# A change to a kernel

A Trainium2 kernel in raw Bass. Each change is traced through the code before it is run; then its result is given, and at the end why.

## The inputs

From the reference program:

~~~python
kernel_name = 'mk_audio_tower_d1_tok_audfeat256_r4_e2315c'
~~~

The reference program's inputs, by name, type and shape:

~~~text
x: float32 [32, 375, 64]
L0_tok_score_proj: float32 [64, 1]
L0_attn_qkv_w: float32 [192, 64]
L0_attn_qkv_b: float32 [192]
L0_attn_proj_w: float32 [64, 64]
L0_attn_proj_b: float32 [64]
L0_attn_logit_scale: float32 [8]
L0_attn_mlp1_w: float32 [96, 2]
L0_attn_mlp1_b: float32 [96]
L0_attn_mlp2_w: float32 [8, 96]
L0_attn_mlp2_b: float32 [8]
L0_ffn_gamma: float32 [64]
L0_ffn_beta: float32 [64]
L0_ffn_Wr: float32 [64, 8]
L0_ffn_br: float32 [8]
L0_ffn_W1: float32 [8, 64, 128]
L0_ffn_b1: float32 [8, 128]
L0_ffn_W2: float32 [8, 128, 64]
L0_ffn_b2: float32 [8, 64]
~~~

## The kernel

This version passes the check below. Parts that the changes do not touch are left out, as marked.

~~~python
import concourse.bass as bass
from concourse import mybir
from contextlib import ExitStack
B, N, C = 32, 375, 64
NSEL = N // 2
H, D = 8, 8
E, HID = 8, 128
META = 96
HALF = (NSEL + 1) // 2
LQ = 2 * HALF
REST = NSEL - HALF
TP, TC = 125, 3
REL = LQ + NSEL - 1
KSCALE = 16.0
WSCALE = 64.0
QW = 32
NCH, CB = 8, 4
CT = 2 * CB
EPS = 1e-5
MAGIC = float(0x5F3759DF)
class Batch:
    def __init__(self, pair, rest):
        self.pair, self.rest = pair, rest
    def __add__(self, d):
        return Batch(self.pair, self.rest + d)
    @property
    def n(self):
        return 2 * self.pair + self.rest
    @property
    def buf(self):
        return self.rest % 2
    @property
    def turn(self):
        return self.pair + self.rest // 2
    def within(self, count):
        return not isinstance(self.pair, int) or 0 <= self.n < count
def passed(eng, sem, value):
    if not isinstance(value, int) or value > 0:
        eng.wait_ge(sem, value)
def held(eng, sem, value, spare):
    passed(eng, sem, value)
    eng.sem_inc(spare, 1)
def audio_tower(nc, x, score_proj, qkv_w, qkv_b, proj_w, proj_b, logit_scale, mlp1_w, mlp1_b,
                mlp2_w, mlp2_b, gamma, beta, Wr, br, W1, b1, W2, b2, rel_log, out):
    f32, f16, i32 = mybir.dt.float32, mybir.dt.float16, mybir.dt.int32
    ALU, ACT, AX = mybir.AluOpType, mybir.ActivationFunctionType, mybir.AxisListType
    bias_dram = nc.dram_tensor("bias_scratch", (3, H, HALF, REL), f16, kind="Internal").ap()
    ctx = ExitStack()
    with ctx:
        def sb(name, shape, dt=f32):
            return ctx.enter_context(nc.sbuf_tensor(name, shape, dt))
        def ps(name, banks):
            return ctx.enter_context(nc.psum_tensor(name, [128, 512 * banks], f32))
        def sem(name):
            return ctx.enter_context(nc.semaphore(name))
        ident = sb("ident", [128, 128])
        ident16 = sb("ident16", [128, 128], f16)
        before = sb("before", [TP, TC, N])
# ... lines 59 to 61 left out
        wscore = sb("wscore", [TP, C])
        w_qkv = sb("w_qkv", [C + 1, 3 * C])
# ... lines 64 to 82 left out
        X = sb("X", [TP, 2, TC, C + 1])
        prod = sb("prod", [TP, TC, C])
# ... lines 85 to 91 left out
        mv = sb("mv", [HALF, 2, 2, 2])
        xn = sb("xn", [HALF, 2, C])
        xnT = sb("xnT", [C + 1, LQ])
        qkv = sb("qkv", [HALF, 2, 2, 3 * C])
        sq = sb("sq", [HALF, 2, 2 * C])
        nv = sb("nv", [HALF, 4 * H + 2])
        ni = sb("ni", [HALF, 4 * H + 2], i32)
        ny = sb("ny", [HALF, 4 * H + 2])
# ... lines 100 to 106 left out
        V = sb("V", [128, 2, 2, H, QW])
        P = sb("P", [128, 4, 4, LQ])
# ... lines 109 to 156 left out
        MA = ps("MA", 1)
        MB = ps("MB", 1)
        MA16 = MA[:, :].bitcast(f16)
        MC = s2[:, 1024:1536]
# ... lines 161 to 170 left out
        S = {n: sem(n) for n in names}
        (c_wscore, c_qkvw, c_qkvb, c_projw, c_projb, c_ls, c_rel, c_mlp, c_moe, c_moeb, const_pool, const_dve, const_act,
         const_pe, bias_stored, bias_loaded, score, ranks_row, rank_done, onehot_done, gathered,
         sel_out, gate_steps, xn_done, xnT_ready, xnT_out, qkv_ready, qkv_out,
         norm_steps, newton_done, stack_dve, stack_hi, max_clear, t1_ready, t1_out, v_done,
         s1_ready, neg_max, t2_ready, t2_out, s2_ready, exp_done, pv_done, oT_out, to_ready,
         on_done, onT_ready, onT_out, pr_ready, h_done, n_stat, n_pool, n_hi, xsT_ready, xsT_out,
         lg_ready, gates, th_done, h_ready, gelu_done, y_ready, y_dve, out_done0,
         out_done1) = [S[n] for n in names]
        x_loaded = [sem("x_loaded0"), sem("x_loaded1")]
        spare = sem("spare")
        out_done = [out_done0, out_done1]
        x_v = x.rearrange("b (p c) f -> b p c f", c=TC)
        FIRST, LAST = 2, B - 6
        def steps(eng, step):
            for t in range(-6, FIRST):
                step(Batch(0, t))
            with eng.Fori(FIRST // 2, LAST // 2) as k:
                step(Batch(k, 0))
                step(Batch(k, 1))
            for t in range(LAST, B + 1):
                step(Batch(0, t))
        def chunk_steps(eng, step):
            for c in range(-2, 2):
                step(Batch(0, c))
            with eng.Fori(1, (NCH - 2) // 2) as k:
                step(Batch(k, 0))
                step(Batch(k, 1))
            for c in range(NCH - 2, NCH):
                step(Batch(0, c))
        block = ctx.enter_context(nc.Block())
        @block.sync
        def _(sp):
            def load_x(b):
                passed(sp, gathered, b.n - 1)
                sp.dma_start(X[:, b.buf, :, 0:C], x_v[b.n, :, :, :]).then_inc(x_loaded[b.buf], 16)
            sp.dma_start(wscore[:, :], score_proj.rearrange("f o -> o f").broadcast_to([TP, C])).then_inc(c_wscore, 16)
            load_x(Batch(0, 0))
            load_x(Batch(0, 1))
# ... lines 210 to 222 left out
            def store(c):
                if not c.within(NCH):
                    return
                sp.wait_ge(y_dve, 24 * (c.n + 1))
                for half, rows in ((0, HALF), (1, REST)):
                    dst = out[bass.ds(c.n * CB, CB), half * HALF:half * HALF + rows, :].rearrange("b p f -> p b f")
                    src = yo[0:rows, c.buf, :, :].rearrange("p (b t) f -> p b t f", t=2)[:, :, half, :]
                    sp.dma_start(dst, src).then_inc(out_done[c.buf], 16)
# ... lines 231 to 234 left out
        def _(pool):
            nc.gpsimd.memset(ident[:, :], 0.0).then_inc(const_pool, 1)
            nc.gpsimd.memset(tiny[:, :], -1e-37).then_inc(const_pool, 1)
            nc.gpsimd.iota(place_i[:, :], pattern=[[1, LQ]], base=0, channel_multiplier=0).then_inc(const_pool, 1)
            nc.gpsimd.iota(prio_i[:, :], pattern=[[-1, E]], base=E, channel_multiplier=0).then_inc(const_pool, 1)
            pool.wait_ge(const_pool, 4)
            nc.gpsimd.affine_select(out=ident[:, :], in_=ident[:, :], compare_op=ALU.not_equal, fill=1.0,
                                    base=0, pattern=[[-1, 128]], channel_multiplier=1).then_inc(const_pool, 1)
            for c in range(TC):
                nc.gpsimd.affine_select(out=before[:, c, :], in_=tiny[:, :], compare_op=ALU.is_gt, fill=0.0,
                                        base=c, pattern=[[-1, TC], [-3, TP]],
                                        channel_multiplier=TC).then_inc(const_pool, 1)
            def newton(sems, count, base, y, v, t):
                for r in range(3):
                    nc.gpsimd.tensor_tensor(t, y, y, ALU.mult).then_inc(sems, 1)
                    pool.wait_ge(sems, base + 4 * r + 1)
                    nc.gpsimd.tensor_tensor(t, t, v, ALU.mult).then_inc(sems, 1)
                    held(pool, sems, base + 4 * r + 2, spare)
                    nc.gpsimd.tensor_scalar(t, t, -0.5, 1.5, ALU.mult, ALU.add).then_inc(sems, 1)
                    pool.wait_ge(sems, base + 4 * r + 3)
                    nc.gpsimd.tensor_tensor(y, y, t, ALU.mult).then_inc(sems, 1)
                    if r < 2 or count > 12:
                        pool.wait_ge(sems, base + 4 * r + 4)
            def step(t):
                b = t + 1
                if b.within(B):
                    pool.wait_ge(qkv_out, 2 * (b.n + 1))
                    held(pool, pv_done, 4 * (b.n - 1), spare)
                    for tile in range(2):
                        nc.gpsimd.tensor_copy(V[0:HALF, b.buf, tile, :, 0:D],
                                              qkv[:, b.buf, tile, 2 * C:3 * C].rearrange("p (h d) -> p h d", d=D)
                                              ).then_inc(v_done, 1)
                b = t + 2
                if b.within(B):
                    held(pool, t2_ready, b.n - 1, spare)
                    nc.gpsimd.memset(stack[:, b.buf, :, 0, :, 24:25].rearrange("p t h o -> p t (h o)"),
                                     0.0).then_inc(max_clear, 1)
                b = t + 5
                if b.within(B):
                    pool.wait_ge(rank_done, TC * (b.n + 1))
                    held(pool, gathered, b.n - 1, spare)
                    for c in range(TC):
                        nc.gpsimd.tensor_scalar(onehot[:, b.buf, c, :], place[:, :], rank[:, b.buf, c:c + 1],
                                                None, ALU.is_equal).then_inc(onehot_done, 1)
                turn = t + 4
                if turn.within(B + 1):
                    pool.wait_ge(norm_steps, 5 * (turn.n + 1))
                    newton(newton_done, 13, 13 * turn.n, ny[:, :], nv[:, :], nt[:, :])
                    passed(pool, stack_dve, 3 * turn.n - 5)
                    nc.gpsimd.tensor_tensor(qk_factor[:, :], ny[:, 0:4 * H],
                                            qk_scale[:, :, :, :].rearrange("p t q h -> p (t q h)"),
                                            ALU.mult).then_inc(newton_done, 1)
# ... lines 287 to 289 left out
            def bc(v):
                return v.rearrange("p (t o) -> p t o", o=1).broadcast_to([HALF, CT, C])
            def rows(v):
                return v.rearrange("p (o f) -> p o f", o=1).broadcast_to([HALF, CT, C])
# ... lines 294 to 322 left out
        def _(act):
            for half in range(2):
                act.dma_start(w_raw[:, half, :], qkv_w[half * META:(half + 1) * META, :]).then_inc(c_qkvw, 16)
            act.dma_start(w_qkv[C:C + 1, :], qkv_b.rearrange("(o n) -> o n", o=1)).then_inc(c_qkvb, 16)
            act.dma_start(wp_raw[:, :], proj_w).then_inc(c_projw, 16)
            act.dma_start(w_proj[C:C + 1, :], proj_b.rearrange("(o n) -> o n", o=1)).then_inc(c_projb, 16)
            act.dma_start(ls[:, :], logit_scale.rearrange("(o n) -> o n", o=1).broadcast_to([HALF, H])).then_inc(c_ls, 16)
            act.dma_start(rel[:, :], rel_log).then_inc(c_rel, 16)
            act.dma_start(m1t[:, :], mlp1_w.rearrange("m c -> c m"), allow_slow_non_contiguous=True).then_inc(c_mlp, 16)
            act.dma_start(m1b[:, :], mlp1_b.rearrange("(m o) -> m o", o=1)).then_inc(c_mlp, 16)
            act.dma_start(m2t[:, :], mlp2_w.rearrange("h m -> m h"), allow_slow_non_contiguous=True).then_inc(c_mlp, 16)
            act.dma_start(m2b[:, :], mlp2_b.rearrange("(o n) -> o n", o=1).broadcast_to([128, H])).then_inc(c_mlp, 16)
            act.wait_ge(c_mlp, 64)
            for r in range(2):
# ... lines 337 to 339 left out
            act.wait_ge(const_pe, 5)
            nc.scalar.activation(w_qkv[0:C, 0:META], MA[0:C, 0:META], ACT.Copy).then_inc(const_act, 1)
            nc.scalar.activation(w_qkv[0:C, META:2 * META], MA[0:C, META:2 * META], ACT.Copy).then_inc(const_act, 1)
            nc.scalar.activation(w_proj[0:C, :], MA[0:C, 192:192 + C], ACT.Copy).then_inc(const_act, 1)
            act.wait_ge(const_dve, 1)
            for half in range(2):
# ... lines 346 to 358 left out
            act.dma_start(b2raw[:, :], b2.rearrange("(o e) d -> o (e d)", o=1)).then_inc(c_moe, 16)
            act.dma_start(br_b[:, :], br.rearrange("(o n) -> o n", o=1).broadcast_to([HALF, E])).then_inc(c_moe, 16)
            act.dma_start(gam[:, :], gamma.rearrange("(o n) -> o n", o=1).broadcast_to([HALF, C])).then_inc(c_moe, 16)
            act.dma_start(bet[:, :], beta.rearrange("(o n) -> o n", o=1).broadcast_to([HALF, C])).then_inc(c_moe, 16)
            act.wait_ge(const_dve, 5)
            act.dma_start(bias_dram.rearrange("r h p w -> p (r h) w"),
                          dist16.rearrange("p r h w -> p (r h) w")).then_inc(bias_stored, 16)
            def exps(b, pair):
                if not b.within(B):
                    return
                rows = HALF - pair % 2
                passed(act, pv_done, 4 * (b.n - 1) + pair + 1)
                for k in range(2):
                    act.wait_ge(s2_ready, 8 * b.n + 2 * pair + k + 1)
                    nc.scalar.activation(P[0:rows, pair, 2 * k:2 * k + 2, :].rearrange("p j l -> p (j l)"),
                                         s2[0:rows, 512 * k:512 * k + 2 * LQ], ACT.Exp,
                                         scale=1.0 / KSCALE).then_inc(exp_done, 1)
            def step(t):
                b = t + (-1)
                if b.within(B):
                    act.wait_ge(pv_done, 4 * (b.n + 1))
                    passed(act, to_ready, b.n)
                    nc.scalar.activation(oT[:, :, :], MB[:, 0:2 * LQ].rearrange("p (g l) -> p g l", g=2),
                                         ACT.Copy).then_inc(oT_out, 1)
                b = t
                if b.within(B):
                    act.wait_ge(t2_ready, b.n + 1)
                    passed(act, s2_ready, 8 * b.n)
                    nc.scalar.activation(qT2[:, :, :], t2_view,
                                         ACT.Copy).then_inc(t2_out, 1)
                b = t + 4
                if b.within(B):
                    act.wait_ge(gathered, b.n + 1)
                    passed(act, gate_steps, 7 * b.n)
                    nc.scalar.activation(sel[:, :, :], MA[0:HALF, 0:2 * (C + 1)].rearrange("p (t f) -> p t f", t=2),
                                         ACT.Copy).then_inc(sel_out, 1)
                    act.wait_ge(sel_out, 2 * b.n + 1)
                    nc.scalar.activation(egate[:, :], sel[:, :, C], ACT.Exp, scale=-1.0).then_inc(sel_out, 1)
                exps(t, 0)
                b = t + (-1)
                if b.within(B):
                    act.wait_ge(onT_ready, b.n + 1)
                    passed(act, pr_ready, b.n)
                    nc.scalar.activation(onT[0:C, :], MB[0:C, 0:LQ], ACT.Copy).then_inc(onT_out, 1)
                exps(t, 1)
                b = t + 3
                if b.within(B):
                    act.wait_ge(xnT_ready, b.n + 1)
                    passed(act, qkv_ready, b.n)
                    nc.scalar.activation(xnT[0:C, :], MC[0:C, 0:LQ], ACT.Copy).then_inc(xnT_out, 1)
                exps(t, 2)
                b = t + 2
                if b.within(B):
                    act.wait_ge(stack_dve, 3 * b.n + 1)
                    passed(act, t2_ready, b.n - 1)
                    nc.scalar.activation(stack[:, b.buf, :, :, :, 0:D].rearrange("p t q h d -> p (t q h) d"),
                                         qn[:, :, :].rearrange("p t (g d) -> p (t g) d", d=D),
                                         ACT.Copy).then_inc(stack_hi, 1)
                    for qk, at in ((0, D), (1, 2 * D)):
                        nc.scalar.activation(stack[:, b.buf, :, qk, :, at:at + D],
                                             qn[:, :, qk * C:(qk + 1) * C].rearrange("p t (h d) -> p t h d", d=D),
                                             ACT.Copy).then_inc(stack_hi, 1)
                b = t + 3
                if b.within(B):
                    act.wait_ge(qkv_ready, b.n + 1)
                    passed(act, v_done, 2 * (b.n - 1))
                    passed(act, stack_dve, 3 * (b.n - 2) + 1)
                    pv = MC[0:HALF, 0:6 * C].rearrange("p (t f) -> p t f", t=2)
                    nc.scalar.activation(qkv[:, b.buf, :, :], pv, ACT.Copy).then_inc(qkv_out, 1)
                    passed(act, norm_steps, 5 * b.n + 1)
                    nc.scalar.activation(sq[:, :, :], pv[:, :, 0:2 * C], ACT.Square).then_inc(qkv_out, 1)
                exps(t, 3)
                b = t + 2
                if b.within(B):
                    act.wait_ge(t1_ready, b.n + 1)
                    passed(act, s1_ready, 8 * (b.n - 1))
                    nc.scalar.activation(qT1[:, b.buf, :, :], t1_view[:, 0, :, :],
                                         ACT.Copy).then_inc(t1_out, 1)
                    passed(act, s2_ready, 8 * (b.n - 1))
                    for hh in range(4):
                        q = slice(32 * hh, 32 * hh + 32)
                        nc.scalar.activation(kT[q, b.buf, :, hh, :],
                                             t1_view[q, 1, :, :],
                                             ACT.Copy).then_inc(t1_out, 1)
            steps(act, step)
            act.wait_ge(const_pe, 22)
            nc.scalar.activation(b1c[:, :], MB[:, 0:E], ACT.Copy).then_inc(const_act, 1)
            act.wait_ge(const_act, CONST_ACT + 1)
            def chunk(c):
                b = c + 2
                layer = c + 1
                for e in range(E):
# ... lines 451 to 457 left out
                    if e == 5 and b.within(NCH):
                        act.wait_ge(n_pool, 31 * b.n + 30)
                        passed(act, xsT_ready, b.n)
                        nc.scalar.activation(xs[:, :, 0:C], n_x[:, :, :], ACT.Copy).then_inc(n_hi, 1)
                if b.within(NCH):
                    act.wait_ge(xsT_ready, b.n + 1)
                    passed(act, h_ready, E * (b.n - 1))
                    passed(act, lg_ready, b.n - 1)
                    nc.scalar.activation(xsT[:, b.buf, :], MA16[:, 0:CT * HALF], ACT.Copy).then_inc(xsT_out, 1)
                    act.wait_ge(gates, 16 * b.n + 13)
                    nc.scalar.activation(th[:, :], dif[:, :], ACT.Tanh, scale=0.5).then_inc(th_done, 1)
            chunk_steps(act, chunk)
        @block.vector
        def _(dve):
            nc.vector.memset(bias_q[64:128, :, :, :], 0.0)
            nc.vector.memset(bias_k[64:128, :, :, :, :], 0.0)
            dve.wait_ge(c_ls, 16)
            nc.vector.tensor_scalar(ls[:, :], ls[:, :], LOG100, None, ALU.min).then_inc(const_dve, 1)
            dve.wait_ge(c_mlp, 64)
            nc.vector.tensor_scalar(m2bs[:, :], m2b[:, :], KSCALE, None, ALU.mult)
            nc.vector.tensor_copy(m2rep[:, :, :], m2t[:, :].rearrange("p (h o) -> p h o", o=1)
                                  .broadcast_to([META, H, 128])).then_inc(const_dve, 1)
            dve.wait_ge(const_act, 7 + 2 * H)
            nc.vector.tensor_copy(dist16[:, 0, :, :], dist[:, 0, :, :]).then_inc(const_dve, 1)
# ... lines 482 to 501 left out
            nc.vector.memset(V[0:HALF, :, :, :, D:D + 1].rearrange("p b t h o -> p (b t) (h o)"), 1.0).then_inc(const_dve, 1)
            def split_max(b, n):
                if not b.within(B):
                    return
                half, j = n // 4, n % 4
                dve.wait_ge(s1_ready, 8 * b.n + n + 1)
                nc.vector.tensor_reduce(stack[:, b.buf, half, 0, 2 * j:2 * j + 2, 24:25],
                                        s1[0:HALF, 512 * (n % 2):512 * (n % 2) + 2 * NSEL].rearrange("p (h m) -> p h m", h=2),
                                        AX.X, ALU.max, negate=True).then_inc(neg_max, 1)
            def step(t):
                squares = sq[:, :, :].rearrange("p t (g d) -> p (t g) d", d=D)
                scored, gated, turn, normed, last = t + 5, t + 4, t + 3, t + 2, t + (-1)
                if last.within(B):
                    dve.wait_ge(to_ready, last.n + 1)
                    to = MB[0:HALF, :].rearrange("p (g w) -> p g w", w=QW)
                    nc.vector.reciprocal(rz[:, :].rearrange("p (g o) -> p g o", o=1), to[:, :, D:D + 1]).then_inc(on_done, 1)
                    dve.wait_ge(on_done, 2 * last.n + 1)
                    nc.vector.tensor_tensor(on[:, :, :].rearrange("p t (g d) -> p (t g) d", d=D), to[:, :, 0:D],
                                            rz[:, :].rearrange("p (g o) -> p g o", o=1).broadcast_to([HALF, 16, D]),
                                            ALU.mult).then_inc(on_done, 1)
                if turn.within(B):
                    b = turn
                    dve.wait_ge(newton_done, 13 * b.n + 12)
                    passed(dve, xnT_ready, b.n)
                    for half in range(2):
                        nc.vector.tensor_scalar(xn[:, half, :], hsel[:, bass.ds(b.n, 1), half, :].rearrange("p o f -> p (o f)"),
                                                mv[:, b.buf, half, 0:1], ny[:, 4 * H + half:4 * H + half + 1], ALU.subtract,
                                                ALU.mult).then_inc(xn_done, 1)
                if normed.within(B):
                    b = normed
                    dve.wait_ge(newton_done, 13 * (b.n + 2))
                    passed(dve, stack_hi, 3 * b.n)
                    nc.vector.tensor_tensor(qn[:, :, :].rearrange("p t (g d) -> p t g d", d=D),
                                            qkv[:, b.buf, :, 0:2 * C].rearrange("p t (g d) -> p t g d", d=D),
                                            qk_factor[:, :].rearrange("p (t g o) -> p t g o", t=2, o=1).broadcast_to([HALF, 2, 2 * H, D]),
                                            ALU.mult).then_inc(stack_dve, 1)
                if gated.within(B):
                    b, k = gated, 7 * gated.n
                    dve.wait_ge(sel_out, 2 * (b.n + 1))
                    nc.vector.tensor_scalar(egate[:, :], egate[:, :], 1.0, None, ALU.add).then_inc(gate_steps, 1)
                    dve.wait_ge(gate_steps, k + 1)
                    nc.vector.reciprocal(gate[:, :], egate[:, :]).then_inc(gate_steps, 1)
                    dve.wait_ge(gate_steps, k + 2)
                    hb = hsel[:, bass.ds(b.n, 1), :, :].rearrange("p o t f -> p (o t) f")
                    nc.vector.tensor_tensor(hb, sel[:, :, 0:C],
                                            gate[:, :].rearrange("p (t o) -> p t o", o=1).broadcast_to([HALF, 2, C]),
                                            ALU.mult).then_inc(gate_steps, 1)
                if scored.within(B):
                    b = scored
                    dve.wait_ge(ranks_row, b.n + 1)
                    passed(dve, onehot_done, TC * (b.n - 1))
                    passed(dve, rank_done, TC * b.n)
                    for c in range(TC):
                        nc.vector.scalar_tensor_tensor(flags[:, c, :], MA[0:TP, 0:N], X[:, b.buf, c, C:C + 1],
                                                       before[:, c, :], ALU.subtract, ALU.is_gt,
                                                       accum_out=rank[:, b.buf, c:c + 1]).then_inc(rank_done, 1)
                if gated.within(B):
                    b, k = gated, 7 * gated.n
                    held(dve, gate_steps, k + 3, spare)
                    for half in range(2):
                        nc.vector.bn_stats(stats[:, half, :], hsel[:, bass.ds(b.n, 1), half, :].rearrange("p o f -> p (o f)")
                                           ).then_inc(gate_steps, 1)
                if gated.within(B):
                    held(dve, gate_steps, k + 5, spare)
                    for half in range(2):
                        nc.vector.bn_aggr(mv[:, gated.buf, half, :], stats[:, half, :]).then_inc(gate_steps, 1)
                if last.within(B):
                    dve.wait_ge(pr_ready, last.n + 1)
                    hb = hsel[:, bass.ds(last.n, 1), :, :].rearrange("p o t f -> p (o t f)")
                    nc.vector.tensor_tensor(hb, hb, MB[0:HALF, 0:2 * C], ALU.add).then_inc(h_done, 1)
                split_max(t + 1, 0)
                if (t + 6).within(B):
                    b = t + 6
                    dve.wait_ge(x_loaded[b.buf], 16 * (b.turn + 1))
                    nc.vector.tensor_tensor(prod[:, :, :], X[:, b.buf, :, 0:C],
                                            wscore[:, :].rearrange("p (o f) -> p o f", o=1).broadcast_to([TP, TC, C]),
                                            ALU.mult).then_inc(score, 1)
                split_max(t + 1, 1)
                if normed.within(B):
                    b = normed
                    dve.wait_ge(stack_hi, 3 * b.n + 1)
                    for qk, at in ((0, 2 * D), (1, D)):
                        nc.vector.tensor_tensor(stack[:, b.buf, :, qk, :, at:at + D],
                                                qn[:, :, qk * C:(qk + 1) * C].rearrange("p t (h d) -> p t h d", d=D),
                                                stack[:, b.buf, :, qk, :, 0:D], ALU.subtract).then_inc(stack_dve, 1)
                if (t + 6).within(B):
                    b = t + 6
                    dve.wait_ge(score, 2 * b.n + 1)
                    passed(dve, gathered, b.n - 1)
                    nc.vector.tensor_reduce(X[:, b.buf, :, C:C + 1], prod[:, :, :], AX.X, ALU.add).then_inc(score, 1)
                split_max(t + 1, 2)
                split_max(t + 1, 3)
                if (t + 4).within(B + 1):
                    b = t + 4
                    k = 5 * b.n
                    passed(dve, qkv_out, 2 * b.n)
                    passed(dve, newton_done, 13 * b.n)
                    nc.vector.tensor_reduce(nv[:, 0:4 * H].rearrange("p (g o) -> p g o", o=1), squares, AX.X,
                                            ALU.add).then_inc(norm_steps, 1)
                    passed(dve, gate_steps, 7 * (b.n + 1) if b.within(B) else 7 * B)
                    nc.vector.tensor_scalar(nv[:, 4 * H:4 * H + 2], mv[:, b.buf, :, 1], EPS, None,
                                            ALU.add).then_inc(norm_steps, 1)
                    dve.wait_ge(norm_steps, k + 1)
                    nc.vector.tensor_scalar(nv[:, 0:4 * H], nv[:, 0:4 * H], 1e-24, None, ALU.max).then_inc(norm_steps, 1)
                    dve.wait_ge(norm_steps, k + 3)
                    nc.vector.tensor_scalar(ni[:, :], nv[:, :].bitcast(i32), 1, None,
                                            ALU.logical_shift_right).then_inc(norm_steps, 1)
                    dve.wait_ge(norm_steps, k + 4)
                    nc.vector.tensor_scalar(ny[:, :].bitcast(i32), ni[:, :], -1.0, MAGIC, ALU.mult,
                                            ALU.add).then_inc(norm_steps, 1)
                split_max(t + 1, 4)
                split_max(t + 1, 5)
                split_max(t + 1, 6)
                split_max(t + 1, 7)
            dve.wait_ge(c_wscore, 16)
            steps(dve, step)
            dve.wait_ge(c_moe, 160)
            nc.vector.tensor_scalar(w1raw[:, :, :], w1raw[:, :, :], WSCALE, None, ALU.mult)
            nc.vector.tensor_scalar(wr_raw[:, :], wr_raw[:, :], WSCALE, None, ALU.mult).then_inc(const_dve, 1)
            dve.wait_ge(const_dve, CONST_DVE + 1)
            nc.vector.tensor_copy(w1s[:, :, 0, :], w1raw[:, :, :])
            nc.vector.tensor_copy(wrs[:, 0, :], wr_raw[:, :])
# ... lines 624 to 629 left out
            def guess(b, again):
# ... lines 631 to 638 left out
                dve.wait_ge(n_stat, k + 16)
                nc.vector.tensor_scalar(n_v[:, :], n_mv[:, :, 1], EPS, None, ALU.add).then_inc(n_stat, 1)
                dve.wait_ge(n_stat, k + 17)
                nc.vector.tensor_scalar(n_i[:, :], n_v[:, :].bitcast(i32), 1, None,
                                        ALU.logical_shift_right).then_inc(n_stat, 1)
                dve.wait_ge(n_stat, k + 18)
                nc.vector.tensor_scalar(n_y[:, :].bitcast(i32), n_i[:, :], -1.0, MAGIC, ALU.mult,
                                        ALU.add).then_inc(n_stat, 1)
            def combine(c, j):
                if not c.within(NCH):
# ... lines 649 to 653 left out
                nc.vector.tensor_tensor(yw[:, j % 2, :, :],
                                        s1[0:HALF, 512 * (j % 2):512 * (j % 2) + 512].rearrange("p (e d) -> p e d", e=E),
                                        wfull[:, c.buf, j, :].rearrange("p (e o) -> p e o", o=1).broadcast_to([HALF, E, C]),
                                        ALU.mult).then_inc(y_dve, 1)
                dve.wait_ge(y_dve, k + 1)
                nc.vector.tensor_reduce(yr[:, j % 2, :].rearrange("p (d o) -> p d o", o=1),
                                        yw[:, j % 2, :, :].rearrange("p e d -> p d e"), AX.X, ALU.add).then_inc(y_dve, 1)
                dve.wait_ge(y_dve, k + 2)
                hb = hsel[:, bass.ds(c.n * CB + j // 2, 1), j % 2, :].rearrange("p o f -> p (o f)")
                nc.vector.tensor_tensor(yo[:, c.buf, j, :], yr[:, j % 2, :], hb, ALU.add).then_inc(y_dve, 1)
            def b8(v):
                return v.rearrange("p (t o) -> p t o", o=1).broadcast_to([HALF, CT, E])
            def over_e(v):
                return v.rearrange("p (o e) -> p o e", o=1).broadcast_to([HALF, CT, E])
            def chunk(c):
# ... lines 669 to 681 left out
                if b.within(NCH):
                    k = 16 * b.n
                    dve.wait_ge(lg_ready, b.n + 1)
                    nc.vector.scalar_tensor_tensor(lg[:, :, :], MA[0:HALF, 0:CT * E].rearrange("p (t e) -> p t e", e=E),
                                                   1.0 / WSCALE, over_e(br_b[:, :]), ALU.mult, ALU.add).then_inc(gates, 1)
                    for r, (src, top, oh) in enumerate(((lg, top1, oh1), (lg2, top2, oh2))):
                        k += 6 * r
                        dve.wait_ge(gates, k + 1)
                        nc.vector.tensor_reduce(top[:, :].rearrange("p (t o) -> p t o", o=1), src[:, :, :], AX.X,
                                                ALU.max).then_inc(gates, 1)
                        dve.wait_ge(gates, k + 2)
                        nc.vector.tensor_tensor(eq[:, :, :], src[:, :, :], b8(top[:, :]), ALU.is_equal).then_inc(gates, 1)
# ... lines 694 to 716 left out
        def _(pe):
# ... lines 718 to 731 left out
            for n in range(2 * H):
# ... lines 733 to 735 left out
                mm(s2[:, 512 * (n % 4):512 * (n % 4) + REL], m2rep[:, h, :], hid[:, r * REL:(r + 1) * REL], start=True,
                   stop=True).then_inc(const_pe, 1)
            def row_max(b, n):
                if not b.within(B):
                    return
                half, j = n // 4, n % 4
                g, hh = j // 2, 2 * (j % 2)
                if n < 2:
                    pe.wait_ge(t1_out, 5 * b.n + 3 + 2 * n)
                passed(pe, neg_max, 8 * b.n + n - 1)
                o = s1[0:HALF, 512 * (n % 2):512 * (n % 2) + 2 * NSEL]
                mm(o, ident16[:, 0:HALF], bias_q[:, half, 2 * j:2 * j + 2, :].rearrange("p h m -> p (h m)"),
                   start=True, stop=False)
                mm(o.rearrange("p (h m) -> p h m", h=2), qT1[:, b.buf, g, half * HALF:(half + 1) * HALF],
                   kT[:, b.buf, g, hh:hh + 2, 0:NSEL], start=False, stop=True).then_inc(s1_ready, 1)
            def logits(b, u):
                if not b.within(B):
                    return
                g, tile, k = u // 4, u // 2 % 2, u % 2
                rows = HALF - tile
                if u == 0:
                    pe.wait_ge(t2_out, b.n + 1)
                passed(pe, exp_done, 8 * b.n + u - 1)
                at, h0 = 512 * k, 4 * g + 2 * k
                for part in range(2):
                    mm(s2[0:rows, at:at + 2 * LQ], ident16[:, 0:rows],
                       bias_k[:, tile, part, h0:h0 + 2, :].rearrange("p h l -> p (h l)"),
                       start=part == 0, stop=part == 1)
                for j in range(2):
                    last = mm(s2[0:rows, at + j * LQ:at + (j + 1) * LQ],
                              kT[:, b.buf, g, 2 * k + j, tile * HALF:tile * HALF + rows], qT2[:, g, :],
                              start=False, stop=True, skip_group_check=True)
                last.then_inc(s2_ready, 1)
            def weigh(b, u):
# ... lines 770 to 773 left out
                if u == 0:
                    pe.wait_ge(v_done, 2 * (b.n + 1))
                    passed(pe, h_done, b.n)
                for hh in range(4):
# ... lines 778 to 781 left out
            def step(t):
                b = t + 4
                if b.within(B):
                    pe.wait_ge(onehot_done, TC * (b.n + 1))
                    for half in range(2):
                        for c in range(TC):
                            last = mm(MA[0:HALF, half * (C + 1):(half + 1) * (C + 1)],
                                      onehot[:, b.buf, c, half * HALF:(half + 1) * HALF], X[:, b.buf, c, :],
                                      start=c == 0, stop=c == TC - 1)
                    last.then_inc(gathered, 1)
                b = t
                if b.within(B):
                    pe.wait_ge(neg_max, 8 * (b.n + 1))
                    pe.wait_ge(t1_out, 5 * min(b.n + 2, B) if isinstance(b.pair, int) else 5 * (b.n + 2))
                    for g in range(2):
                        for half in range(2):
                            last = nc.tensor.transpose(t2_view[:, g, half * HALF:(half + 1) * HALF],
                                                       stack[:, b.buf, half, 0, 4 * g:4 * g + 4, :].rearrange("p h w -> p (h w)"),
                                                       ident16[0:HALF, 0:HALF])
                    last.then_inc(t2_ready, 1)
                b = t + (-1)
                if b.within(B):
                    pe.wait_ge(oT_out, b.n + 1)
                    for half in range(2):
                        for g in range(2):
                            last = nc.tensor.transpose(MB[0:HALF, (2 * half + g) * 128:(2 * half + g + 1) * 128],
                                                       oT[:, g, half * HALF:(half + 1) * HALF], ident[:, :])
                    last.then_inc(to_ready, 1)
                logits(t, 0)
                logits(t, 1)
                b = t + (-1)
                if b.within(B):
                    held(pe, on_done, 2 * (b.n + 1), spare)
                    for half in range(2):
                        last = nc.tensor.transpose(MB[0:C, half * HALF:(half + 1) * HALF], on[:, half, :],
                                                   ident[0:HALF, 0:HALF])
                    last.then_inc(onT_ready, 1)
                logits(t, 2)
                b = t + 5
                if b.within(B):
                    pe.wait_ge(score, 2 * (b.n + 1))
                    passed(pe, sel_out, 2 * b.n - 1)
                    for c in range(TC):
                        last = nc.tensor.transpose(MA[0:TP, c * TP:(c + 1) * TP],
                                                   X[:, b.buf, c, C:C + 1].broadcast_to([TP, TP]), ident[0:TP, 0:TP])
                    last.then_inc(ranks_row, 1)
                logits(t, 3)
                b = t + 3
                if b.within(B):
                    passed(pe, qkv_out, 2 * b.n)
                    held(pe, xn_done, 2 * (b.n + 1), spare)
                    for half in range(2):
                        last = nc.tensor.transpose(MC[0:C, half * HALF:(half + 1) * HALF], xn[:, half, :],
                                                   ident[0:HALF, 0:HALF])
                    last.then_inc(xnT_ready, 1)
                b = t + (-1)
                if b.within(B):
                    pe.wait_ge(onT_out, b.n + 1)
                    for half in range(2):
                        last = mm(MB[0:HALF, half * C:(half + 1) * C], onT[:, half * HALF:(half + 1) * HALF], w_proj[:, :],
                                  start=True, stop=True)
                    last.then_inc(pr_ready, 1)
                logits(t, 4)
                logits(t, 5)
                b = t + 3
                if b.within(B):
                    pe.wait_ge(xnT_out, b.n + 1)
                    for half in range(2):
                        last = mm(MC[0:HALF, half * 3 * C:(half + 1) * 3 * C], xnT[:, half * HALF:(half + 1) * HALF],
                                  w_qkv[:, :], start=True, stop=True)
                    last.then_inc(qkv_ready, 1)
                logits(t, 6)
                logits(t, 7)
                row_max(t + 1, 0)
                row_max(t + 1, 1)
                weigh(t, 0)
                row_max(t + 1, 2)
                b = t + 2
                if b.within(B):
                    pe.wait_ge(stack_dve, 3 * (b.n + 1))
                    pe.wait_ge(stack_hi, 3 * (b.n + 1))
                    pe.wait_ge(max_clear, b.n + 1)
                    passed(pe, t2_out, b.n - 1)
# ... lines 865 to 886 left out
            pe.wait_ge(h_done, B)
            nc.tensor.transpose(MB[:, 0:E], b1raw[:, :], ident[0:E, 0:E]).then_inc(const_pe, 1)
            pe.wait_ge(const_dve, CONST_DVE + 3)
            def first(c, e):
                if not c.within(NCH):
                    return
                if e == 0:
                    pe.wait_ge(xsT_out, c.n + 1)
                passed(pe, gelu_done, E * c.n + e - 1)
                for k in range(2):
                    at = 1024 * (e % 2) + 512 * k
                    for part in range(2):
                        last = mm(s2[:, at:at + 376], w1s[:, e, part, :], xsT[:, c.buf, 376 * k:376 * (k + 1)],
                                  start=part == 0, stop=part == 1)
                last.then_inc(h_ready, 1)
# ... lines 902 to 933 left out
CONST_DVE = 7
CONST_ACT = 7 + 2 * H
_INS = ["x", "L0_tok_score_proj", "L0_attn_qkv_w", "L0_attn_qkv_b", "L0_attn_proj_w", "L0_attn_proj_b",
# ... lines 937 to 939 left out
def kernel(**inputs):
# ... lines 941 to 948 left out
    for name in _INS:
        a = np.ascontiguousarray(inputs[name])
        arrays[f"in_{name}_dram"] = a
        args.append(nc.dram_tensor(f"in_{name}_dram", a.shape, mybir.dt.from_np(a.dtype), kind="ExternalInput").ap())
    arrays["rel_log_dram"] = rel_log
    args.append(nc.dram_tensor("rel_log_dram", rel_log.shape, mybir.dt.float32, kind="ExternalInput").ap())
    args.append(nc.dram_tensor("out_dram", (B, NSEL, C), mybir.dt.float32, kind="ExternalOutput").ap())
# ... lines 956 to 959 left out
~~~

## The check

Each version is built for the chip and then run in the instruction-level simulator with its race detector on. The run must end, and the outputs must be finite and agree with the reference within bounds. A version can fail by a data race, a semaphore race, a deadlock, NaN or inf, wrong values, a read of memory that it has not written, or a refusal by the build. The simulator fills memory that was never written with NaN and refuses most reads of bytes that still belong to an earlier tile.

## Change 1, to the kernel above

~~~diff
--- before.py
+++ after.py
@@ -395,6 +395,11 @@
                     act.wait_ge(sel_out, 2 * b.n + 1)
                     nc.scalar.activation(egate[:, :], sel[:, :, C], ACT.Exp, scale=-1.0).then_inc(sel_out, 1)
                 exps(t, 0)
+                b = t + 3
+                if b.within(B):
+                    act.wait_ge(xnT_ready, b.n + 1)
+                    passed(act, qkv_ready, b.n)
+                    nc.scalar.activation(xnT[0:C, :], MC[0:C, 0:LQ], ACT.Copy).then_inc(xnT_out, 1)
                 b = t + (-1)
                 if b.within(B):
                     act.wait_ge(onT_ready, b.n + 1)
@@ -403,9 +408,13 @@
                 exps(t, 1)
                 b = t + 3
                 if b.within(B):
-                    act.wait_ge(xnT_ready, b.n + 1)
-                    passed(act, qkv_ready, b.n)
-                    nc.scalar.activation(xnT[0:C, :], MC[0:C, 0:LQ], ACT.Copy).then_inc(xnT_out, 1)
+                    act.wait_ge(qkv_ready, b.n + 1)
+                    passed(act, v_done, 2 * (b.n - 1))
+                    passed(act, stack_dve, 3 * (b.n - 2) + 1)
+                    pv = MC[0:HALF, 0:6 * C].rearrange("p (t f) -> p t f", t=2)
+                    nc.scalar.activation(qkv[:, b.buf, :, :], pv, ACT.Copy).then_inc(qkv_out, 1)
+                    passed(act, norm_steps, 5 * b.n + 1)
+                    nc.scalar.activation(sq[:, :, :], pv[:, :, 0:2 * C], ACT.Square).then_inc(qkv_out, 1)
                 exps(t, 2)
                 b = t + 2
                 if b.within(B):
@@ -418,15 +427,6 @@
                         nc.scalar.activation(stack[:, b.buf, :, qk, :, at:at + D],
                                              qn[:, :, qk * C:(qk + 1) * C].rearrange("p t (h d) -> p t h d", d=D),
                                              ACT.Copy).then_inc(stack_hi, 1)
-                b = t + 3
-                if b.within(B):
-                    act.wait_ge(qkv_ready, b.n + 1)
-                    passed(act, v_done, 2 * (b.n - 1))
-                    passed(act, stack_dve, 3 * (b.n - 2) + 1)
-                    pv = MC[0:HALF, 0:6 * C].rearrange("p (t f) -> p t f", t=2)
-                    nc.scalar.activation(qkv[:, b.buf, :, :], pv, ACT.Copy).then_inc(qkv_out, 1)
-                    passed(act, norm_steps, 5 * b.n + 1)
-                    nc.scalar.activation(sq[:, :, :], pv[:, :, 0:2 * C], ACT.Square).then_inc(qkv_out, 1)
                 exps(t, 3)
                 b = t + 2
                 if b.within(B):
@@ -511,6 +511,17 @@
             def step(t):
                 squares = sq[:, :, :].rearrange("p t (g d) -> p (t g) d", d=D)
                 scored, gated, turn, normed, last = t + 5, t + 4, t + 3, t + 2, t + (-1)
+                if (t + 6).within(B):
+                    b = t + 6
+                    dve.wait_ge(x_loaded[b.buf], 16 * (b.turn + 1))
+                    nc.vector.tensor_tensor(prod[:, :, :], X[:, b.buf, :, 0:C],
+                                            wscore[:, :].rearrange("p (o f) -> p o f", o=1).broadcast_to([TP, TC, C]),
+                                            ALU.mult).then_inc(score, 1)
+                if (t + 6).within(B):
+                    b = t + 6
+                    dve.wait_ge(score, 2 * b.n + 1)
+                    passed(dve, gathered, b.n - 1)
+                    nc.vector.tensor_reduce(X[:, b.buf, :, C:C + 1], prod[:, :, :], AX.X, ALU.add).then_inc(score, 1)
                 if last.within(B):
                     dve.wait_ge(to_ready, last.n + 1)
                     to = MB[0:HALF, :].rearrange("p (g w) -> p g w", w=QW)
@@ -555,27 +566,43 @@
                         nc.vector.scalar_tensor_tensor(flags[:, c, :], MA[0:TP, 0:N], X[:, b.buf, c, C:C + 1],
                                                        before[:, c, :], ALU.subtract, ALU.is_gt,
                                                        accum_out=rank[:, b.buf, c:c + 1]).then_inc(rank_done, 1)
+                if (t + 4).within(B + 1):
+                    b, p = t + 4, 5 * (t + 4).n
+                    passed(dve, qkv_out, 2 * b.n)
+                    passed(dve, newton_done, 13 * b.n)
+                    nc.vector.tensor_reduce(nv[:, 0:4 * H].rearrange("p (g o) -> p g o", o=1), squares, AX.X,
+                                            ALU.add).then_inc(norm_steps, 1)
                 if gated.within(B):
                     b, k = gated, 7 * gated.n
                     held(dve, gate_steps, k + 3, spare)
                     for half in range(2):
                         nc.vector.bn_stats(stats[:, half, :], hsel[:, bass.ds(b.n, 1), half, :].rearrange("p o f -> p (o f)")
                                            ).then_inc(gate_steps, 1)
+                if (t + 4).within(B + 1):
+                    dve.wait_ge(norm_steps, p + 1)
+                    nc.vector.tensor_scalar(nv[:, 0:4 * H], nv[:, 0:4 * H], 1e-24, None, ALU.max).then_inc(norm_steps, 1)
                 if gated.within(B):
                     held(dve, gate_steps, k + 5, spare)
                     for half in range(2):
                         nc.vector.bn_aggr(mv[:, gated.buf, half, :], stats[:, half, :]).then_inc(gate_steps, 1)
+                if (t + 4).within(B + 1):
+                    b = t + 4
+                    passed(dve, gate_steps, 7 * (b.n + 1) if b.within(B) else 7 * B)
+                    nc.vector.tensor_scalar(nv[:, 4 * H:4 * H + 2], mv[:, b.buf, :, 1], EPS, None,
+                                            ALU.add).then_inc(norm_steps, 1)
                 if last.within(B):
                     dve.wait_ge(pr_ready, last.n + 1)
                     hb = hsel[:, bass.ds(last.n, 1), :, :].rearrange("p o t f -> p (o t f)")
                     nc.vector.tensor_tensor(hb, hb, MB[0:HALF, 0:2 * C], ALU.add).then_inc(h_done, 1)
+                if (t + 4).within(B + 1):
+                    dve.wait_ge(norm_steps, p + 3)
+                    nc.vector.tensor_scalar(ni[:, :], nv[:, :].bitcast(i32), 1, None,
+                                            ALU.logical_shift_right).then_inc(norm_steps, 1)
                 split_max(t + 1, 0)
-                if (t + 6).within(B):
-                    b = t + 6
-                    dve.wait_ge(x_loaded[b.buf], 16 * (b.turn + 1))
-                    nc.vector.tensor_tensor(prod[:, :, :], X[:, b.buf, :, 0:C],
-                                            wscore[:, :].rearrange("p (o f) -> p o f", o=1).broadcast_to([TP, TC, C]),
-                                            ALU.mult).then_inc(score, 1)
+                if (t + 4).within(B + 1):
+                    dve.wait_ge(norm_steps, p + 4)
+                    nc.vector.tensor_scalar(ny[:, :].bitcast(i32), ni[:, :], -1.0, MAGIC, ALU.mult,
+                                            ALU.add).then_inc(norm_steps, 1)
                 split_max(t + 1, 1)
                 if normed.within(B):
                     b = normed
@@ -584,31 +611,8 @@
                         nc.vector.tensor_tensor(stack[:, b.buf, :, qk, :, at:at + D],
                                                 qn[:, :, qk * C:(qk + 1) * C].rearrange("p t (h d) -> p t h d", d=D),
                                                 stack[:, b.buf, :, qk, :, 0:D], ALU.subtract).then_inc(stack_dve, 1)
-                if (t + 6).within(B):
-                    b = t + 6
-                    dve.wait_ge(score, 2 * b.n + 1)
-                    passed(dve, gathered, b.n - 1)
-                    nc.vector.tensor_reduce(X[:, b.buf, :, C:C + 1], prod[:, :, :], AX.X, ALU.add).then_inc(score, 1)
                 split_max(t + 1, 2)
                 split_max(t + 1, 3)
-                if (t + 4).within(B + 1):
-                    b = t + 4
-                    k = 5 * b.n
-                    passed(dve, qkv_out, 2 * b.n)
-                    passed(dve, newton_done, 13 * b.n)
-                    nc.vector.tensor_reduce(nv[:, 0:4 * H].rearrange("p (g o) -> p g o", o=1), squares, AX.X,
-                                            ALU.add).then_inc(norm_steps, 1)
-                    passed(dve, gate_steps, 7 * (b.n + 1) if b.within(B) else 7 * B)
-                    nc.vector.tensor_scalar(nv[:, 4 * H:4 * H + 2], mv[:, b.buf, :, 1], EPS, None,
-                                            ALU.add).then_inc(norm_steps, 1)
-                    dve.wait_ge(norm_steps, k + 1)
-                    nc.vector.tensor_scalar(nv[:, 0:4 * H], nv[:, 0:4 * H], 1e-24, None, ALU.max).then_inc(norm_steps, 1)
-                    dve.wait_ge(norm_steps, k + 3)
-                    nc.vector.tensor_scalar(ni[:, :], nv[:, :].bitcast(i32), 1, None,
-                                            ALU.logical_shift_right).then_inc(norm_steps, 1)
-                    dve.wait_ge(norm_steps, k + 4)
-                    nc.vector.tensor_scalar(ny[:, :].bitcast(i32), ni[:, :], -1.0, MAGIC, ALU.mult,
-                                            ALU.add).then_inc(norm_steps, 1)
                 split_max(t + 1, 4)
                 split_max(t + 1, 5)
                 split_max(t + 1, 6)
@@ -808,6 +812,22 @@
                                                        oT[:, g, half * HALF:(half + 1) * HALF], ident[:, :])
                     last.then_inc(to_ready, 1)
                 logits(t, 0)
+                b = t + 3
+                if b.within(B):
+                    passed(pe, qkv_out, 2 * b.n)
+                    held(pe, xn_done, 2 * (b.n + 1), spare)
+                    for half in range(2):
+                        last = nc.tensor.transpose(MC[0:C, half * HALF:(half + 1) * HALF], xn[:, half, :],
+                                                   ident[0:HALF, 0:HALF])
+                    last.then_inc(xnT_ready, 1)
+                b = t + 5
+                if b.within(B):
+                    pe.wait_ge(score, 2 * (b.n + 1))
+                    passed(pe, sel_out, 2 * b.n - 1)
+                    for c in range(TC):
+                        last = nc.tensor.transpose(MA[0:TP, c * TP:(c + 1) * TP],
+                                                   X[:, b.buf, c, C:C + 1].broadcast_to([TP, TP]), ident[0:TP, 0:TP])
+                    last.then_inc(ranks_row, 1)
                 logits(t, 1)
                 b = t + (-1)
                 if b.within(B):
@@ -817,23 +837,14 @@
                                                    ident[0:HALF, 0:HALF])
                     last.then_inc(onT_ready, 1)
                 logits(t, 2)
-                b = t + 5
-                if b.within(B):
-                    pe.wait_ge(score, 2 * (b.n + 1))
-                    passed(pe, sel_out, 2 * b.n - 1)
-                    for c in range(TC):
-                        last = nc.tensor.transpose(MA[0:TP, c * TP:(c + 1) * TP],
-                                                   X[:, b.buf, c, C:C + 1].broadcast_to([TP, TP]), ident[0:TP, 0:TP])
-                    last.then_inc(ranks_row, 1)
+                b = t + 3
+                if b.within(B):
+                    pe.wait_ge(xnT_out, b.n + 1)
+                    for half in range(2):
+                        last = mm(MC[0:HALF, half * 3 * C:(half + 1) * 3 * C], xnT[:, half * HALF:(half + 1) * HALF],
+                                  w_qkv[:, :], start=True, stop=True)
+                    last.then_inc(qkv_ready, 1)
                 logits(t, 3)
-                b = t + 3
-                if b.within(B):
-                    passed(pe, qkv_out, 2 * b.n)
-                    held(pe, xn_done, 2 * (b.n + 1), spare)
-                    for half in range(2):
-                        last = nc.tensor.transpose(MC[0:C, half * HALF:(half + 1) * HALF], xn[:, half, :],
-                                                   ident[0:HALF, 0:HALF])
-                    last.then_inc(xnT_ready, 1)
                 b = t + (-1)
                 if b.within(B):
                     pe.wait_ge(onT_out, b.n + 1)
@@ -843,13 +854,6 @@
                     last.then_inc(pr_ready, 1)
                 logits(t, 4)
                 logits(t, 5)
-                b = t + 3
-                if b.within(B):
-                    pe.wait_ge(xnT_out, b.n + 1)
-                    for half in range(2):
-                        last = mm(MC[0:HALF, half * 3 * C:(half + 1) * 3 * C], xnT[:, half * HALF:(half + 1) * HALF],
-                                  w_qkv[:, :], start=True, stop=True)
-                    last.then_inc(qkv_ready, 1)
                 logits(t, 6)
                 logits(t, 7)
                 row_max(t + 1, 0)
~~~

### Trace

1. Hunks in order.
 - ACT: `xnT` copy (t+3) moves from after `exps(t, 1)` to after `exps(t, 0)`; touches MC, `xnT`, `xnT_out`.
 - ACT: `qkv`/`sq` copies (t+3) move from after the stack block to before `exps(t, 2)`; MC, `qkv_out`.
 - DVE: score product and reduce (t+6) move to the head of `step`; `prod`, `X[..., C]`, `score`.
 - DVE: norm chain (t+4) is split up and moved earlier; max becomes increment 2 and EPS increment 3; `nv`, `ni`, `ny`, `norm_steps`. The new name `p` holds its base.
 - PE: `xnT` transpose (t+3) and ranks (t+5) move after `logits(t, 0)`; the qkv matmul moves after `logits(t, 2)`; MC, MA.

2. ACT and PE on MC. Could MC be overwritten before it is read? The transpose keeps `passed(pe, qkv_out, 2 * b.n)`, so both reads of the previous batch are over. The matmul keeps `pe.wait_ge(xnT_out, b.n + 1)`, and the ACT reads keep `xnT_ready` and `qkv_ready`. Logits write s2 columns 0 and 512, while MC starts at 1024: another bank, as the Trainium skill's 512-fp32 bank has it. The waits close it.

3. Destinations on ACT. `qkv[:, b.buf]` at t=10 is batch 13; its old content is batch 11. `v_done` >= 24 covers V of batches 0..11, and `stack_dve` >= 34 is qn of batch 11. `sq` needs `norm_steps` >= 66, the first increment of turn 13, which is still the reduce of batch 12's squares. `xnT` waits `qkv_ready` >= 13. All moved with their blocks.

4. Norm counts. The order is now reduce p+1, max p+2, EPS p+3, shift p+4, magic p+5. Max waits p+1; shift waits p+3, which includes max and EPS; magic waits p+4. Pool waits 5*(turn+1), so all five. The Vector page says a same-engine read after write needs a semaphore, and each such read has one. EPS waits `gate_steps` 7*(b+1): 1+1+1+2+2 = 7, so both aggregates are in. `k` still holds 7*gated.n at `k + 5`, because the inserted block sets only `b` and `p`; aggregation uses `gated.buf`. At t=28, b=B: `gated` is absent, `p` is defined and the wait is 7*B, which was reached.

5. Does writing `nv`/`ny` early meet Pool? The reduce waits `newton_done` 13*b.n, so every Newton turn before it, `qk_factor` included, is complete. DVE's own `ny` readers, the xn instructions of t+3, stand earlier in the strict FIFO. Closed.

6. Deadlock from the early reduce: DVE step 10 now stops for `qkv_out` 28, which is ACT's `sq` of batch 13 in step 10. ACT first needs:
 - `pv_done` 40, PE step 9;
 - `t2_ready` 11, on `neg_max` 88 from DVE step 9;
 - `gathered` 15, on onehot 14 from Pool step 9;
 - `gate_steps` 98, DVE step 9.
 `exps(10, 0)` needs logits 0 and 1. Between them PE waits `xn_done` 28 (DVE turn block, before the reduce) and ranks on `score` 32 (DVE step 9) and `sel_out` 29 (ACT's sel copy before the exps). `onT` needs `on_done` 20, also before the reduce. `exps(10, 1)` needs logits 2 and 3; the matmul between them needs `xnT_out`, which ACT gives before `onT`. ACT's `v_done` 24 comes from Pool step 10's first block, needing `pv_done` 40. Nothing needs `h_done` or a split_max of step 10. No cycle.

7. Does DVE's own scored block, before the reduce, stall? It needs `ranks_row` 16, which PE issues after `logits(10, 0)` and the transpose; both are fed as in step 6. After the reduce, `split_max(11, 0)` needs row_max after logits 7, hence `exps(10, 2)`, which stands after `sq` on ACT. `sq` waits turn 13's reduce, DVE step 9. ACT's stack block waits `stack_dve` 37, issued before the reduce. No cycle.

8. Score at the head. At t=10, b=16: `x_loaded` follows SP's load, which waits `gathered` 15; the reduce waits the same. PE gathers batch 14 at the top of step 10 from onehot of Pool step 9. So slot 0's readers are finished, and DVE step 9's tail is not blocked. First trips: t=-6 scores batch 0; t=-5 ranks it; t=-4 scores batch 2 after `gathered` 1, from onehot 0 at Pool step -5. Last: t=25 scores batch 31. `prod` is reread under `score` 2*b.n+1, and its overwrite follows in FIFO order.

9. MA. Earlier ranks overwrite MA only after `sel_out` 2*b.n-1, the sel copy of batch 14 for b=15. The next gather waits onehot, hence `rank_done`, hence DVE's reads. Start-up: the first ranks wait `score`, and DVE had passed `const_act` 7+2H, so the ACT constant reads are over.

10. Turn 0 reduces `sq` before any ACT write, at t=-4; lines 482 to 501, which may initialize it, are left out. It read `sq` at the same batch count before the change, and ACT's first `sq` write still waits `norm_steps` 1. Left-out parts of weigh and PE's preamble are not guessed at.

11. Last boundary: t=28 reduces for b=32 on `qkv_out` 64, which ACT posts in the same step for batch 31. The later uses of MC follow `h_done` B.

12. Weighing: no unordered access and no cycle was found. The riskiest change is the early squares reduce; it closes with `passed(dve, qkv_out, 2 * b.n)`, whose producers need only earlier DVE work. The renumbered chain closes with `dve.wait_ge(norm_steps, p + 3)`. The forecast is a pass.

Verdict before the run: it passes the check (chance of passing: 91 in 100).

### Result

The version failed with a data race.

~~~text
RaceCondition: Single-core race (core 0)
WRITE(prod) without proper synchronization with prior op READ(prod) which is DVE instruction #25, but this WRITE is only synchronized with DVE instructions through #24.
Prior Instruction I-2301 : DVE TensorReduce wait:S[score]>=1 out=[dt.float32@X_set+64:[[390, 125], [65, 3]]] in=[dt.float32@prod_set:[[192, 125], [64, 3], [1, 64]]] op=AluOpType.add axis=AxisListType.X  update:S[score]++1
Current Instruction I-2303 : DVE TensorTensor wait:S[x_loaded1]>=16 out=[dt.float32@prod_set:[[192, 125], [1, 192]]] in=[dt.float32@X_set+195:[[390, 125], [65, 3], [1, 64]], dt.float32@wscore_set:[[64, 125], [0, 3], [1, 64]]] op=AluOpType.mult  update:S[score]++1
~~~

## Trying a fix

The message sets the `prod` multiply at t=-5 (I-2303, `x_loaded1` >= 16) against the reduce at t=-6 (I-2301, DVE #25), which still reads batch 0's `prod`. That reduce waited only `score` >= 1, so DVE is known complete through #24. Before the change, the scored block stood between them: `ranks_row` 1 comes from PE after `score` 2. Moving the product to the head of `step` removed that proof, and queue order is not completion. Later steps have the same gap, since `ranks_row` covers batch b-2 for product b. The repair must prove all 2*b.n earlier score increments before product b; a wait in front of the multiply serves every trip. The other moved writes are closed: `ny` by `qkv_out`, `nv` and `ni` by `newton_done`.

~~~diff
--- before.py
+++ after.py
@@ -514,4 +514,5 @@
                 if (t + 6).within(B):
                     b = t + 6
+                    passed(dve, score, 2 * b.n)
                     dve.wait_ge(x_loaded[b.buf], 16 * (b.turn + 1))
                     nc.vector.tensor_tensor(prod[:, :, :], X[:, b.buf, :, 0:C],
~~~

Product b now starts after reduce b-1 has finished; for b=1 the count is 2, and for b=0 the wait is skipped. All counted increments were issued earlier on DVE, so no cycle arises. The next product's increment is also ordered after those PE counts. The later `score` 2*b.n+1 wait covers the previous step's tail, including the `qn` readers. The remaining risk is a second fault in left-out lines or in the last trips, which have no product; there the `split_max` waits order the tail. Chance of passing: 88 in 100.

The patched version passed the check.

The run confirms that the added `score` wait cures the fault. It leaves all moves of change 1 in place. It was not run on a chip.

The sentence "Later steps have the same gap" in the try is false. Only `t=-5` lacks proof, because the load of batch 1 waits for nothing. From `t=-4` on, the load of batch b waits `gathered` b-1. That count needs the onehot of batch b-2 and so its `rank_done` increments, which DVE issues after reduce b-1 in the step before. The `x_loaded` wait therefore already covers that reduce, and the added wait is needed only for product 1.

## Why change 1 failed

The rule comes from the message: a wait proves the queue only up to the instruction whose increment it counts, and queue order alone does not order a read before a later write of `prod`.

On a chip it is unclear: the Trainium skill's PSUM and Vector pages give a strict FIFO and measure stale read-after-write, but do not settle write-after-read.

The trace in hindsight. Step 8 went wrong: "`prod` is reread under `score` 2*b.n+1, and its overwrite follows in FIFO order." It took issue order for completion. Step 8 traced the first trips for `X`, not for `prod`. Nor did it ask what the old position gave: the `ranks_row` wait ahead of the multiply.

Step 5 closes the overwrite of `ny` on the same "strict FIFO" ground, which is no proof either. The patched version keeps that code. One wait that protects it is `passed(dve, qkv_out, 2 * b.n)` before the reduce: that count needs `qkv_ready`, hence the transpose that waited `xn_done`, so the `xn` reads of `ny` are over. Step 12's "no unordered access" falls with step 8. The semaphore counts recounted in steps 4, 6 and 8 hold.

To carry over. When a block that overwrites a tile moves ahead of a wait on the same engine, check for every trip, the first ones included, that some remaining wait or an explicit drain proves the last reader of the old bytes complete, since the race detector does not take DVE's queue order for that.
